# A change to a kernel

A Trainium2 kernel in raw Bass. Each change is traced through the code before it is run; then its result is given, and at the end why.

## The inputs

From the reference program:

~~~python
kernel_name = 'mk_adj_resnorm_d4_adj_r2_343e44'
~~~

The reference program's inputs, by name, type and shape:

~~~text
x: float32 [32, 256, 384]
adj: bool [32, 256, 256]
L0_gnn_W: float32 [12, 384, 32]
L0_gnn_b: float32 [32]
L0_gnn_w_src: float32 [12, 32, 1]
L0_gnn_w_dst: float32 [12, 32, 1]
L0_gnn_H_w: float32 [384, 384]
L0_gnn_H_b: float32 [384]
L1_gnn_Wq: float32 [384, 384]
L1_gnn_bq: float32 [384]
L1_gnn_Wk: float32 [384, 384]
L1_gnn_bk: float32 [384]
L1_gnn_Wv: float32 [384, 384]
L1_gnn_bv: float32 [384]
L1_gnn_Wf: float32 [384, 384]
L1_gnn_bf: float32 [384]
L2_gnn_W: float32 [12, 384, 32]
L2_gnn_b: float32 [32]
L2_gnn_w_src: float32 [12, 32, 1]
L2_gnn_w_dst: float32 [12, 32, 1]
L2_gnn_H_w: float32 [384, 384]
L2_gnn_H_b: float32 [384]
L3_gnn_W: float32 [12, 384, 32]
L3_gnn_b: float32 [32]
L3_gnn_w_src: float32 [12, 32, 1]
L3_gnn_w_dst: float32 [12, 32, 1]
L3_gnn_H_w: float32 [384, 384]
L3_gnn_H_b: float32 [384]
~~~

## The kernel

This version passes the check below. Parts that the changes do not touch are left out, as marked.

~~~python
import concourse.bass as bass
from concourse import mybir
from contextlib import ExitStack
P = 128
WSCALE = 64.0
EPS = 1e-5
NEG = 9.0e15
class Graph:
    def __init__(self, pairs, layer, half, parity):
        self.pairs, self.layer, self.half, self.p = pairs, layer, half, parity
        self.s = half * 2 + parity
    def moved(self, halves, parity):
# ... lines 13 to 15 left out
        elif isinstance(half, int) and half == self.pairs:
# ... lines 17 to 22 left out
    def before(self):
        return self.moved(-1, self.p)
# ... lines 25 to 31 left out
    def __init__(self, sem, graphs, layers, per=1):
        self.sem, self.graphs, self.layers, self.per = sem, graphs, layers, per
    def at(self, graph, k=None):
        base = sum(self.per * self.graphs for layer in self.layers if layer < graph.layer)
        if graph.layer not in self.layers:
            return base
        value = graph.s * self.per + (base + (self.per if k is None else k))
        return max(value, 0) if isinstance(value, int) else value
# ... lines 40 to 44 left out
    def at(self, graph):
        if graph.layer < 0:
            return 0
        return graph.half * 16 + (graph.layer * 16 * (self.graphs // 2) + 16)
def residual_graph_layers(nc, a, out):
# ... lines 50 to 60 left out
    LAYERS, ATT = 4, 1
    GATS = tuple(layer for layer in range(LAYERS) if layer != ATT)
# ... lines 63 to 69 left out
    with ctx:
# ... lines 71 to 100 left out
        eps_whole = sb("eps_whole", [P, NT])
        eps_half = sb("eps_half", [P, NT])
# ... lines 103 to 125 left out
        buf_c = sb("buf_c", [P, 2 * NT * C])
# ... lines 127 to 195 left out
        def normalise_factors(graph, eps):
            nc.gpsimd.wait_ge(mv_ready.sem, mv_ready.at(graph))
            nc.gpsimd.tensor_tensor(var_eps[:, :], mean_var[:, :, 1], eps, ALU.add).then_inc(veps_ready.sem, 1)
            nc.gpsimd.wait_ge(veps_ready.sem, veps_ready.at(graph))
            nc.gpsimd.tensor_tensor(rstd[:, :], var_eps[:, :], minus_half[:, :], ALU.pow)\
                .then_inc(rstd_ready.sem, 1)
            nc.gpsimd.wait_ge(rstd_ready.sem, rstd_ready.at(graph))
            nc.gpsimd.tensor_tensor(mean_rstd[:, :], mean_var[:, :, 0], rstd[:, :], ALU.mult)\
                .then_inc(mr_ready.sem, 1)
            nc.gpsimd.wait_ge(mr_ready.sem, mr_ready.at(graph))
            nc.gpsimd.tensor_tensor(shift[:, :], mean_rstd[:, :], minus_one[:, :], ALU.mult)\
                .then_inc(shift_ready.sem, 1)
        def normalise_apply(graph):
            nc.scalar.wait_ge(shift_ready.sem, shift_ready.at(graph))
            nc.scalar.wait_ge(saved.of(graph), saved.at(graph.before()))
            for t in range(NT):
                nc.scalar.activation(x_out[:, graph.p, t, :], y[:, t, :], ACT.Identity, bias=shift[:, t:t + 1],
                                     scale=rstd[:, t:t + 1]).then_inc(normed.sem, 1)
# ... lines 214 to 258 left out
        gate_ps_ready = Signal(sem("gate_ps_ready"), B, GATS, NT)
        gate_t_ready = Signal(sem("gate_t_ready"), B, GATS)
# ... lines 261 to 269 left out
        delta_ready = Signal(sem("delta_ready"), B, GATS)
        gated_ready = Signal(sem("gated_ready"), B, GATS)
# ... lines 272 to 377 left out
        def load_x(sp, g):
# ... lines 379 to 381 left out
            sp.wait_ge(xt_ready.sem, xt_ready.at(g.before()))
            src = x_dram[g.s] if g.layer == 0 else x_all[:, g.s]
            sp.dma_start(x_in[:, g.p], src).then_inc(x_loaded.of(g), 16)
        def load_res(sp, g):
            sp.wait_ge(y_ready.sem, y_ready.at(g.before()))
# ... lines 387 to 395 left out
        END = graph(LAYERS - 1, B // 2 - 1, 1)
        def exists(g):
            return 0 <= g.layer < LAYERS
        def is_gat(g):
            return g.layer in GATS
        def is_att(g):
            return g.layer == ATT
# ... lines 403 to 414 left out
        with nc.Block() as block:
# ... lines 416 to 431 left out
            def _(pool):
# ... lines 433 to 436 left out
                nc.gpsimd.memset(eps_whole[:, :], EPS)
                nc.gpsimd.memset(eps_half[:, :], EPS / 4)
# ... lines 439 to 453 left out
        with nc.Block() as block:
            @block.sync
            def _(sp):
                def step(g):
                    ahead = g.next().next()
                    if exists(ahead):
                        load_x(sp, ahead)
                    load_res(sp, g)
                    if exists(g.prev()):
# ... lines 463 to 473 left out
                store(sp, END)
                sp.wait_ge(saved.of(END.prev()), saved.at(END.prev()))
                sp.wait_ge(saved.of(END), saved.at(END))
            @block.tensor
            def _(pe):
# ... lines 479 to 550 left out
                def gat_step(g):
                    n, ahead = g.next(), g.next().next()
                    for j in range(PAIRS):
                        if exists(n):
                            if j < NT:
                                values(n, j)
                            elif j == 2:
                                transpose_th(n)
                            elif j == 3:
                                scores(n)
                            elif j == 5:
# ... lines 562 to 564 left out
                                if exists(ahead):
# ... lines 566 to 570 left out
                        if exists(n):
# ... lines 572 to 574 left out
                            elif j == 5:
# ... lines 576 to 633 left out
                def att_step(g):
                    n, b, ahead = g.next(), g.prev(), g.next().next()
                    for h in range(MH):
# ... lines 637 to 641 left out
                        if h == 1 and is_att(b):
# ... lines 643 to 654 left out
                        if h in (4, 5) and is_att(b):
# ... lines 656 to 676 left out
                def gat_to_att(g):
                    n, ahead = g.next(), g.next().next()
                    for j in range(PAIRS):
# ... lines 680 to 685 left out
                        elif j == 2:
# ... lines 687 to 689 left out
                        elif j == 4:
                            project_k(n, range(KC))
                        elif j == 5:
# ... lines 693 to 699 left out
                def att_to_gat(g):
                    n, b, ahead = g.next(), g.prev(), g.next().next()
                    for h in range(MH):
# ... lines 703 to 707 left out
                        elif h == 1:
                            transpose_att(b)
                        elif h == 2:
                            pe.wait_ge(attlo_ready.sem, attlo_ready.at(b))
                            transpose_th(n)
                        elif h == 3:
                            scores(n)
                        elif h == 4:
                            pe.wait_ge(h_sb_ready.sem, h_sb_ready.at(n))
                            project_out(b, 0)
                            project_out(b, 1)
                        elif h == 5:
                            transpose_scores(n)
                        attend(g, h)
                        if h + 2 < MH:
                            score(g, h + 2)
                    pe.wait_ge(y_ready.sem, y_ready.at(b))
                    gate(n, 0)
                    broadcast_dmax(n)
                    gate(n, 1)
                    pe.wait_ge(drel_ready.sem, drel_ready.at(n))
                    transpose_att(g)
                    pe.wait_ge(pt_lo_ready.sem, pt_lo_ready.at(g))
                    broadcast_s(n, 0)
                    broadcast_s(n, 1)
                    pe.wait_ge(gate_t_ready.sem, gate_t_ready.at(n))
                    pe.wait_ge(attlo_ready.sem, attlo_ready.at(g))
                    transpose_x(ahead)
                    project_out(g, 0)
                    project_out(g, 1)
                    pe.wait_ge(y_ready.sem, y_ready.at(g))
                for layer in range(LAYERS):
                    if layer == ATT:
                        pipeline(pe, layer, att_step, att_step, att_to_gat)
                    else:
                        pipeline(pe, layer, first if layer == 0 else gat_step, gat_step,
                                 gat_to_att if layer + 1 == ATT else gat_step)
            @block.scalar
            def _(act):
                def load_mask(g):
                    if is_att(g.before()):
                        act.wait_ge(negm_ready.sem, negm_ready.at(g.before()))
                    else:
                        act.wait_ge(w_ready.sem, w_ready.at(g.before()))
                    src = adjT_dram if is_gat(g) else adj_dram
                    act.dma_start(mask[:, g.p], src[g.s]).then_inc(mask_loaded.of(g), 16)
                def split_hi(g):
                    act.wait_ge(xt_ready.sem, xt_ready.at(g))
                    if is_att(g.before()):
                        act.wait_ge(k_ps_ready.sem, k_ps_ready.at(g.before()))
                        act.wait_ge(v_ps_ready.sem, v_ps_ready.at(g.before()))
                    else:
                        act.wait_ge(gate_ps_ready.sem, gate_ps_ready.at(g.before()))
                    nc.scalar.activation(x_hi[:, g.p], tr_ps, ACT.Copy).then_inc(hi_ready.sem, 1)
                def tanh_h(g):
                    act.wait_ge(h_ready.sem, h_ready.at(g))
                    nc.scalar.activation(th, ps_h[:, :, 0:C], ACT.Tanh, scale=1.0 / WSCALE).then_inc(th_ready.sem, 1)
                def keep_thT(g):
                    act.wait_ge(tht_ready.sem, tht_ready.at(g))
                    nc.scalar.activation(thT, tr_ps, ACT.Copy).then_inc(tht_sb_ready.sem, 1)
                def keep_h(g):
                    act.wait_ge(hb_ready.sem, hb_ready.at(g))
                    act.wait_ge(vals_ready.sem, vals_ready.at(g.prev()))
                    act.wait_ge(gvals_ready.sem, gvals_ready.at(g.prev()))
                    nc.scalar.activation(h_sb[:, :, :, 0:E], ps_h[:, :, 0:C].rearrange("p t (h e) -> p t h e", e=E), ACT.Copy)\
                        .then_inc(h_sb_ready.sem, 1)
                def exp_gd(g):
                    act.wait_ge(drel_ready.sem, drel_ready.at(g))
                    nc.scalar.activation(D[:, :, :], below[:, :, :], ACT.Exp, scale=-0.2)
                    nc.scalar.activation(G[:, :, :], below[:, :, :], ACT.Exp, scale=-0.8)
                    nc.scalar.activation(b_node[:, g.p], above[:, :, :], ACT.Exp, scale=-0.8).then_inc(gd_ready.sem, 1)
                def negate_adj(g):
                    act.wait_ge(mask_loaded.of(g), mask_loaded.at(g))
                    nc.scalar.activation(neg_adj[:, g.p], mask[:, g.p], ACT.Copy, scale=-1.0)\
                        .then_inc(neg_adj_ready.sem, 1)
                def keep_vals_hi(g):
                    act.wait_ge(v_scaled.sem, v_scaled.at(g))
                    nc.scalar.activation(vals[g.p][:, 0, :, :, 0:EV], h_sb[:, :, :, :], ACT.Copy)\
                        .then_inc(vals_hi.sem, 1)
                def keep_gvals_hi(g):
                    act.wait_ge(gv_scaled.sem, gv_scaled.at(g))
                    nc.scalar.activation(vals[g.p][:, 0, :, :, EV:2 * EV], gvals, ACT.Copy).then_inc(gvals_hi.sem, 1)
                def gate_tanh(g):
                    act.wait_ge(gate_ps_ready.sem, gate_ps_ready.at(g))
                    nc.scalar.activation(gate4[:, g.p], ps_h[:, :, 0:C], ACT.Tanh, scale=0.5 / WSCALE)\
                        .then_inc(gate_t_ready.sem, 1)
                def gate_scale(g):
                    act.wait_ge(gate_t_ready.sem, gate_t_ready.at(g))
                    nc.scalar.activation(gate4[:, g.p], gate4[:, g.p], ACT.Copy, scale=0.25, bias=0.25)\
                        .then_inc(gate_ready.sem, 1)
                def exp_z(g):
                    act.wait_ge(z_ready.sem, z_ready.at(g))
                    act.wait_ge(y_ready.sem, y_ready.at(g.prev()))
                    nc.scalar.activation(z_exp, z_flat, ACT.Exp).then_inc(zexp_ready.sem, 1)
                def gat_step(g):
                    n, b, ahead = g.next(), g.prev(), g.next().next()
                    if exists(n):
                        load_mask(n)
                    if is_gat(b):
                        exp_z(b)
                    if prepares_next(g):
                        for which in (WV, WF) if g.layer + 1 == ATT else (W, H):
                            split_weights_hi(act, g.layer + 1, which)
                    if exists(n):
                        tanh_h(n)
# ... lines 813 to 829 stand in the diff
                        last = nc.scalar.activation(qT[:, g.p, e, :], qk_ps[:, e, :], ACT.Identity,
                                                    bias=bias_col[:, 0, e:e + 1], scale=1.0 / (WSCALE * DH ** 0.5))
                    last.then_inc(q_ready.sem, 1)
                def keep_v_hi(g):
                    act.wait_ge(v_ps_ready.sem, v_ps_ready.at(g))
                    src = ps_h[:, :, 0:C].rearrange("p t (h e) -> p t h e", e=DH)
                    nc.scalar.activation(v_sb[g.p][:, 0, :, :, 0:DH], src, ACT.Copy, scale=1.0 / WSCALE)\
                        .then_inc(v_hi_ready.sem, 1)
                def exp_scores(g, h):
                    act.wait_ge(max_ready.sem, max_ready.at(g, h + 1))
                    act.wait_ge(pt_ps_ready.sem, pt_ps_ready.at(g, h - 1))
                    for t in range(NT):
                        last = nc.scalar.activation(probs[:, h % 2, t, :], ps_b[:, h % 2, t * N:(t + 1) * N],
                                                    ACT.Exp, bias=row_max[:, h % 2, t:t + 1])
                    last.then_inc(p_ready.sem, 1)
                def keep_probsT_hi(g, h):
                    act.wait_ge(pt_ps_ready.sem, pt_ps_ready.at(g, h + 1))
                    act.wait_ge(att_ps_ready.sem, att_ps_ready.at(g, h - 1))
                    nc.scalar.activation(probsT[h % 2][:, 0].rearrange("p t q -> p (t q)"), ps_b[:, h % 2, :],
                                         ACT.Copy).then_inc(pt_hi_ready.sem, 1)
                def att_split_hi(g):
                    act.wait_ge(attT_ready.sem, attT_ready.at(g))
                    act.wait_ge(out_ready.sem, out_ready.at(g.prev()))
                    nc.scalar.activation(att_hi[:, :, :], tr_ps, ACT.Copy).then_inc(atthi_ready.sem, 1)
                def att_step(g):
                    n, b, ahead = g.next(), g.prev(), g.next().next()
                    load_mask(n)
                    keep_probsT_hi(g, 0)
                    exp_scores(g, 1)
                    if is_att(b):
                        normalise_apply(b.prev())
                    else:
                        act.wait_ge(gated_ready.sem, gated_ready.at(b))
                    keep_q(n)
                    keep_probsT_hi(g, 1)
                    exp_scores(g, 2)
                    if is_att(b):
                        att_split_hi(b)
                    keep_probsT_hi(g, 2)
                    exp_scores(g, 3)
                    keep_probsT_hi(g, 3)
                    exp_scores(g, 4)
                    keep_v_hi(n)
                    keep_probsT_hi(g, 4)
                    exp_scores(g, 5)
                    split_hi(ahead)
                    if n.ends_layer():
                        act.wait_ge(v_ps_ready.sem, v_ps_ready.at(n))
                        split_weights_hi(act, n.layer + 1, W)
                        split_weights_hi(act, n.layer + 1, H)
                    keep_probsT_hi(g, 5)
                    exp_scores(n, 0)
                def first(g):
                    if g.layer == 0:
                        load_mask(g)
                        split_hi(g)
                        tanh_h(g)
                        keep_thT(g)
                        keep_h(g)
                        negate_adj(g)
                        exp_gd(g)
                        keep_vals_hi(g)
                        gate_tanh(g)
                        split_hi(g.next())
                        keep_gvals_hi(g)
                        gate_scale(g)
                    gat_step(g)
                def gat_to_att(g):
                    n, b, ahead = g.next(), g.prev(), g.next().next()
                    load_mask(n)
                    exp_z(b)
                    act.wait_ge(gate_ps_ready.sem, gate_ps_ready.at(g))
                    split_weights_hi(act, ATT, WQ)
                    split_weights_hi(act, ATT, WK)
                    keep_v_hi(n)
                    act.wait_ge(gated_ready.sem, gated_ready.at(b))
                    act.wait_ge(rows_ready, ATT + 1)
                    keep_q(n)
                    normalise_apply(b)
                    split_hi(ahead)
                    exp_z(g)
                    exp_scores(n, 0)
                def att_to_gat(g):
                    n, b, ahead = g.next(), g.prev(), g.next().next()
                    load_mask(n)
                    keep_probsT_hi(g, 0)
                    exp_scores(g, 1)
                    normalise_apply(b.prev())
                    keep_probsT_hi(g, 1)
                    exp_scores(g, 2)
                    att_split_hi(b)
                    act.wait_ge(attT_ready.sem, attT_ready.at(b))
                    tanh_h(n)
                    keep_probsT_hi(g, 2)
                    exp_scores(g, 3)
                    keep_thT(n)
                    keep_h(n)
                    keep_probsT_hi(g, 3)
                    exp_scores(g, 4)
# ... lines 929 to 935 stand in the diff
                    keep_gvals_hi(n)
                    act.wait_ge(gvals_ready.sem, gvals_ready.at(n))
                    att_split_hi(g)
                    split_hi(ahead)
# ... lines 940 to 945 stand in the diff
                    else:
                        pipeline(act, layer, first, gat_step, gat_to_att if layer + 1 == ATT else gat_step)
                exp_z(END)
                normalise_apply(END)
            @block.vector
            def _(dve):
                def split_lo(g):
                    dve.wait_ge(hi_ready.sem, hi_ready.at(g))
                    nc.vector.tensor_tensor(x_lo[:, g.p], tr_ps, x_hi[:, g.p], ALU.subtract)\
                        .then_inc(lo_ready.sem, 1)
                def keep_scores(g):
                    dve.wait_ge(sd_ps_ready.sem, sd_ps_ready.at(g))
                    nc.vector.tensor_copy(sd[:, :, :], sd_ps).then_inc(sd_ready.sem, 1)
                def max_targets(g):
                    dve.wait_ge(sdt_ready.sem, sdt_ready.at(g))
                    nc.vector.tensor_reduce(d_max[:, :], dT_ps, AX.X, ALU.max).then_inc(dmax_ready.sem, 1)
                    dve.wait_ge(dmax_ready.sem, dmax_ready.at(g))
                    nc.vector.tensor_scalar(s_pos[:, :], sT_ps, d_max[:, 0:1], 0.0, ALU.add, ALU.max)\
                        .then_inc(spos_ready.sem, 1)
                    nc.vector.tensor_scalar(d_max_diag[:, :], ident[0:HEADS, 0:HEADS], d_max[:, 0:1], None, ALU.mult)\
                        .then_inc(diag_ready.sem, 1)
                def split_s(g):
                    part = lambda q: s_parts[32 * q:32 * q + HEADS, g.p, :]
                    dve.wait_ge(spos_ready.sem, spos_ready.at(g))
                    nc.vector.tensor_copy(part(0), s_pos[:, :]).then_inc(s_hi_ready.sem, 1)
                    dve.wait_ge(s_hi_ready.sem, s_hi_ready.at(g))
                    nc.vector.tensor_tensor(part(1), s_pos[:, :], part(0), ALU.subtract).then_inc(parts_ready.sem, 1)
                def relative_scores(g):
                    dve.wait_ge(dmax_ps_ready.sem, dmax_ps_ready.at(g))
                    m = dmax_ps.rearrange("p (o h) -> p o h", o=1).to_broadcast([P, NT, HEADS])
                    nc.vector.tensor_tensor(above[:, :, :], sd[:, :, 0:HEADS], m, ALU.add).then_inc(above_ready.sem, 1)
                    nc.vector.tensor_tensor(below[:, :, :], m, sd[:, :, HEADS:2 * HEADS], ALU.subtract)
                    dve.wait_ge(above_ready.sem, above_ready.at(g))
                    nc.vector.tensor_scalar(above[:, :, :], above[:, :, :], 0.0, None, ALU.max)\
                        .then_inc(drel_ready.sem, 1)
                def weights(g, j):
                    if j == 0:
                        dve.wait_ge(mask_loaded.of(g), mask_loaded.at(g))
                        dve.wait_ge(drel_ready.sem, drel_ready.at(g))
                    dve.wait_ge(bcast_ready.sem, bcast_ready.at(g, j + 1))
                    for i in range(2):
                        h = 2 * j + i
                        dve.wait_ge(summed.sem, summed.at(g, h - NW + 1))
                        for m in range(NT):
                            last = nc.vector.scalar_tensor_tensor(
                                w_att[:, h % NW, m, :], ps_b[:, j % 2, i * N:(i + 1) * N], below[:, m, h:h + 1],
                                mask[:, g.p, m, :], op0=ALU.is_lt, op1=ALU.mult)
                        last.then_inc(w_ready.sem, 1)
                def keep_vals_lo(g):
                    dve.wait_ge(vals_hi.sem, vals_hi.at(g))
                    nc.vector.tensor_tensor(vals[g.p][:, 1, :, :, 0:EV], h_sb[:, :, :, :],
                                            vals[g.p][:, 0, :, :, 0:EV], ALU.subtract).then_inc(vals_ready.sem, 1)
                def weigh_half(g, half):
                    heads = slice(half * HALF, (half + 1) * HALF)
                    b = b_node[:, g.p, :, heads].rearrange("p t (h o) -> p t h o", o=1).to_broadcast([P, NT, HALF, EV])
                    dve.wait_ge(summed.sem, summed.at(g, (half + 1) * HALF))
                    if half == 0:
                        dve.wait_ge(tht_ready.sem, tht_ready.at(g.next()))
                    nc.vector.tensor_tensor(weighed[:, :, heads, :], sums[:, :, :, 0, :], b, ALU.mult)\
                        .then_inc(half_scaled.sem, 1)
                    dve.wait_ge(half_scaled.sem, half_scaled.at(g, half + 1))
                    nc.vector.tensor_tensor(weighed[:, :, heads, :], weighed[:, :, heads, :], sums[:, :, :, 1, :],
                                            ALU.subtract).then_inc(half_read.sem, 1)
                def gat_divide(g):
                    weigh_half(g, 1)
                    r = rden[:, :, :].rearrange("p t (h o) -> p t h o", o=1)
                    dve.wait_ge(half_read.sem, half_read.at(g))
                    nc.vector.reciprocal(r, weighed[:, :, :, E:EV]).then_inc(rden_ready.sem, 1)
                    dve.wait_ge(rden_ready.sem, rden_ready.at(g))
                    dve.wait_ge(gated_ready.sem, gated_ready.at(g.prev()))
                    nc.vector.tensor_tensor(z, weighed[:, :, :, 0:E], r.to_broadcast([P, NT, HEADS, E]), ALU.mult)\
                        .then_inc(z_ready.sem, 1)
                def elu(g):
                    dve.wait_ge(zexp_ready.sem, zexp_ready.at(g))
                    nc.vector.tensor_scalar(z_flat, z_flat, 0.0, -1.0, ALU.max, ALU.add).then_inc(zpos_ready.sem, 1)
                    dve.wait_ge(zpos_ready.sem, zpos_ready.at(g))
                    nc.vector.scalar_tensor_tensor(z_exp, z_exp, 1.0, z_flat, op0=ALU.min, op1=ALU.add)\
                        .then_inc(elu_ready.sem, 1)
                def normalise_rows(g):
                    normalise_stats(g)
                    settle(g)
                    normalise_moments(g)
                def gat_step(g):
                    n, b, ahead = g.next(), g.prev(), g.next().next()
                    if is_gat(b):
                        gat_divide(b)
                    weights(g, 1)
                    if is_gat(b):
                        elu(b)
                    for j in range(2, 5):
                        weights(g, j)
                        if j == 3:
                            weigh_half(g, 0)
                        if prepares_next(g) and j < 4:
                            which = ((WV, WF) if g.layer + 1 == ATT else (W, H))[j - 2]
# ... lines 1041 to 1059 stand in the diff
                    nc.vector.tensor_scalar(neg_mask[g.p], mask[:, g.p], -1.0, NEG, ALU.add, ALU.mult)\
                        .then_inc(negm_ready.sem, 1)
                def keep_k(g):
                    dve.wait_ge(k_ps_ready.sem, k_ps_ready.at(g))
                    for e in range(KC):
                        last = nc.vector.tensor_scalar(kT[g.p][:, e, :], qk_ps[:, e, :], 1.0 / WSCALE,
                                                       bias_col[:, 1, e:e + 1], ALU.mult, ALU.add)
                    last.then_inc(k_ready.sem, 1)
                def max_scores(g, h):
                    dve.wait_ge(s_ready.sem, s_ready.at(g, h + 1))
                    dve.wait_ge(p_ready.sem, p_ready.at(g, h - 1))
                    nc.vector.tensor_reduce(row_max[:, h % 2, :], ps_b[:, h % 2, :].rearrange("p (t k) -> p t k", t=NT),
                                            AX.X, ALU.max, negate=True).then_inc(max_ready.sem, 1)
                def keep_probsT_lo(g, h):
                    dve.wait_ge(pt_hi_ready.sem, pt_hi_ready.at(g, h + 1))
                    nc.vector.tensor_tensor(probsT[h % 2][:, 1].rearrange("p t q -> p (t q)"), ps_b[:, h % 2, :],
                                            probsT[h % 2][:, 0].rearrange("p t q -> p (t q)"), ALU.subtract)\
                        .then_inc(pt_lo_ready.sem, 1)
                def keep_v_lo(g):
                    dve.wait_ge(v_hi_ready.sem, v_hi_ready.at(g))
                    nc.vector.scalar_tensor_tensor(v_sb[g.p][:, 1, :, :, 0:DH],
                                                   ps_h[:, :, 0:C].rearrange("p t (h e) -> p t h e", e=DH),
                                                   1.0 / WSCALE, v_sb[g.p][:, 0, :, :, 0:DH],
                                                   op0=ALU.mult, op1=ALU.subtract).then_inc(v_ready.sem, 1)
                def att_divide(g):
                    dve.wait_ge(att_ps_ready.sem, att_ps_ready.at(g))
                    dve.wait_ge(attT_ready.sem, attT_ready.at(g.prev()))
                    o = ps_o[:, :, 0:MH * DV].rearrange("p t (h e) -> p t h e", e=DV)
                    r = rden[:, :, 0:MH].rearrange("p t (h o) -> p t h o", o=1)
                    nc.vector.reciprocal(r, o[:, :, :, DH:DV]).then_inc(mden_ready.sem, 1)
                    dve.wait_ge(mden_ready.sem, mden_ready.at(g))
                    nc.vector.tensor_tensor(att, o[:, :, :, 0:DH], r.to_broadcast([P, NT, MH, DH]), ALU.mult)\
                        .then_inc(att_ready.sem, 1)
                def att_split_lo(g):
                    dve.wait_ge(atthi_ready.sem, atthi_ready.at(g))
                    nc.vector.tensor_tensor(att_lo[:, :, :], tr_ps, att_hi[:, :, :], ALU.subtract)\
                        .then_inc(attlo_ready.sem, 1)
                def add_residual(g):
                    dve.wait_ge(out_ready.sem, out_ready.at(g))
                    dve.wait_ge(res_loaded.of(g), res_loaded.at(g))
                    dve.wait_ge(normed.sem, normed.at(g.prev()))
                    nc.vector.scalar_tensor_tensor(y[:, :, :], ps_h[:, :, 0:C], 1.0 / WSCALE, x_res[:, g.p],
                                                   op0=ALU.mult, op1=ALU.add).then_inc(y_ready.sem, 1)
                def ones_column(g):
                    nc.vector.memset(v_sb[g.p][:, 0, :, :, DH:DV], 1.0)
                    nc.vector.memset(v_sb[g.p][:, 1, :, :, DH:DV], 0.0)
                def att_step(g):
                    n, b, ahead = g.next(), g.prev(), g.next().next()
                    if is_att(b):
                        att_divide(b)
                    keep_probsT_lo(g, 0)
                    max_scores(g, 2)
                    if is_att(b):
                        negate_mask(n)
                    keep_probsT_lo(g, 1)
                    if is_att(b):
                        att_split_lo(b)
                    max_scores(g, 3)
                    keep_probsT_lo(g, 2)
                    if not is_att(b):
                        normalise_rows(b)
                        negate_mask(n)
                    keep_k(n)
                    max_scores(g, 4)
                    if prepares_next(g):
                        prepare_rows(dve, g.layer + 1)
                    keep_probsT_lo(g, 3)
                    keep_v_lo(n)
                    max_scores(g, 5)
                    keep_probsT_lo(g, 4)
                    split_lo(ahead)
                    if n.ends_layer():
                        dve.wait_ge(v_ps_ready.sem, v_ps_ready.at(n))
                        split_weights_lo(dve, n.layer + 1, W)
                    max_scores(n, 0)
                    keep_probsT_lo(g, 5)
                    if is_att(b):
                        add_residual(b)
                        normalise_stats(b)
                    max_scores(n, 1)
                    if is_att(b):
# ... lines 1141 to 1144 left out
                def first(g):
                    if g.layer == 0:
                        split_lo(g)
                        keep_scores(g)
                        max_targets(g)
                        split_s(g)
                        relative_scores(g)
                        weights(g, 0)
                        keep_vals_lo(g)
                        split_lo(g.next())
                    gat_step(g)
                def gat_to_att(g):
                    n, b, ahead = g.next(), g.prev(), g.next().next()
                    gat_divide(b)
                    ones_column(n)
                    weights(g, 1)
                    elu(b)
                    dve.wait_ge(gate_ps_ready.sem, gate_ps_ready.at(g))
                    split_weights_lo(dve, ATT, WQ)
                    split_weights_lo(dve, ATT, WK)
                    keep_v_lo(n)
                    for j in range(2, 5):
                        weights(g, j)
                        if j == 3:
                            weigh_half(g, 0)
                    normalise_rows(b)
                    dve.wait_ge(gvals_ready.sem, gvals_ready.at(g))
                    weights(g, 5)
                    keep_k(n)
                    negate_mask(n)
                    split_lo(ahead)
                    gat_divide(g)
                    max_scores(n, 0)
                    max_scores(n, 1)
                    elu(g)
                    ones_column(ahead)
                def att_to_gat(g):
                    n, b, ahead = g.next(), g.prev(), g.next().next()
                    att_divide(b)
                    keep_probsT_lo(g, 0)
                    max_scores(g, 2)
                    keep_probsT_lo(g, 1)
                    att_split_lo(b)
                    max_scores(g, 3)
                    keep_probsT_lo(g, 2)
                    max_scores(g, 4)
                    keep_probsT_lo(g, 3)
                    keep_scores(n)
                    max_scores(g, 5)
                    keep_probsT_lo(g, 4)
                    keep_probsT_lo(g, 5)
                    add_residual(b)
                    normalise_rows(b)
                    max_targets(n)
                    split_s(n)
                    dve.wait_ge(tht_ready.sem, tht_ready.at(n))
                    att_divide(g)
                    relative_scores(n)
                    dve.wait_ge(pt_ps_ready.sem, pt_ps_ready.at(g))
                    weights(n, 0)
                    keep_vals_lo(n)
                    att_split_lo(g)
                    add_residual(g)
                    split_lo(ahead)
                for layer in range(LAYERS):
                    if layer == ATT:
                        pipeline(dve, layer, att_step, att_step, att_to_gat)
                    else:
                        pipeline(dve, layer, first, gat_step, gat_to_att if layer + 1 == ATT else gat_step)
                gat_divide(END)
                elu(END)
                normalise_rows(END)
            @block.gpsimd
            def _(pool):
                def gat_back(g):
                    pool.wait_ge(res_loaded.of(g), res_loaded.at(g))
                    pool.wait_ge(elu_ready.sem, elu_ready.at(g))
                    nc.gpsimd.tensor_tensor(z_flat, z_exp, x_res[:, g.p], ALU.subtract)\
                        .then_inc(delta_ready.sem, 1)
                    pool.wait_ge(gate_ready.sem, gate_ready.at(g))
                    pool.wait_ge(delta_ready.sem, delta_ready.at(g))
                    nc.gpsimd.tensor_tensor(z_exp, z_flat, gate4[:, g.p], ALU.mult)\
                        .then_inc(gated_ready.sem, 1)
# ... lines 1228 to 1234 stand in the diff
                    d = D[:, :, :].rearrange("p t (h o) -> p t h o", o=1)
                    gg = G[:, :, :].rearrange("p t (h o) -> p t h o", o=1)
                    nc.gpsimd.tensor_tensor(h_sb[:, :, :, E:EV], d, wscale[:, :, :, :], ALU.mult)\
                        .then_inc(d64_ready.sem, 1)
                    nc.gpsimd.tensor_tensor(h_sb[:, :, :, 0:E], h_sb[:, :, :, 0:E],
                                            d.to_broadcast([P, NT, HEADS, E]), ALU.mult).then_inc(v_scaled.sem, 1)
                    pool.wait_ge(v_scaled.sem, v_scaled.at(g))
                    pool.wait_ge(d64_ready.sem, d64_ready.at(g))
                    if is_att(g.prev()):
# ... lines 1244 to 1249 stand in the diff
                                            vals[g.p][:, 0, :, :, EV:2 * EV], ALU.subtract).then_inc(gvals_ready.sem, 1)
                def step(g):
# ... lines 1252 to 1268 stand in the diff
            "L3_gnn_w_src", "L3_gnn_w_dst", "L3_gnn_H_w", "L3_gnn_H_b"]
def kernel(**inputs):
    import numpy as np
    import concourse.bacc as bacc
    from concourse import mybir as _mybir
    from concourse.bass_utils import run_bass_kernel_spmd
    arrays = {"x": np.asarray(inputs["x"])}
    adj = np.asarray(inputs["adj"])
    arrays["adj"] = adj
    arrays["adjT"] = adj.transpose(0, 2, 1)
    for name in _WEIGHTS:
        w = np.asarray(inputs[name])
        if name.endswith("gnn_W"):
            w = w.transpose(1, 0, 2).reshape(w.shape[1], -1)
        elif name.endswith("H_w"):
            w = w.T
        elif name.endswith(("w_src", "w_dst")):
            w = w.reshape(-1, 128).T
            name = name.replace("w_", "w")
        elif name.endswith(("bq", "bk")):
            w = w.reshape(-1, 128).T
        arrays[name] = w
    heads, e, chunks = 12, 32, 3
    p = np.arange(128)
    arrays["c_ident"] = np.eye(128, dtype=np.float32)
    arrays["c_head_of"] = np.stack([((k * 128 + p)[:, None] // e == np.arange(heads)[None]) for k in range(chunks)],
                                   axis=1).astype(np.float32)
    arrays["c_part_of"] = (p[:64, None] % 32 == np.arange(heads)[None]).astype(np.float32)
    arrays["c_row_pq"] = np.array([[0, 1, 1, 0], [1, -1, 1, 0], [0, 1, 0, 1], [1, -1, 0, 1]], np.float32)
    nc = bacc.Bacc("TRN2", target_bir_lowering=False, num_devices=1)
    args, ins = {}, {}
    for name, v in arrays.items():
        v = np.ascontiguousarray(v)
        ins[f"in_{name}"] = v
        args[name] = nc.dram_tensor(f"in_{name}", v.shape, _mybir.dt.from_np(v.dtype), kind="ExternalInput").ap()
    out = nc.dram_tensor("out_x", arrays["x"].shape, _mybir.dt.float32, kind="ExternalOutput").ap()
    residual_graph_layers(nc, args, out)
    r = run_bass_kernel_spmd(nc, [ins], core_ids=[0])
    return r.results[0]["out_x"]
~~~

## The check

Each version is built for the chip and then run in the instruction-level simulator with its race detector on. The run must end, and the outputs must be finite and agree with the reference within bounds. A version can fail by a data race, a semaphore race, a deadlock, NaN or inf, wrong values, a read of memory that it has not written, or a refusal by the build. The simulator fills memory that was never written with NaN and refuses most reads of bytes that still belong to an earlier tile.

## Change 1, to the kernel above

~~~diff
--- before.py
+++ after.py
@@ -813,17 +813,17 @@
                         keep_thT(n)
                         keep_h(n)
                         negate_adj(n)
-                    if exists(b):
-                        normalise_apply(b)
                     if exists(n):
                         exp_gd(n)
-                        keep_vals_hi(n)
                         gate_tanh(n)
                     if exists(ahead):
                         split_hi(ahead)
                     if exists(n):
+                        keep_vals_hi(n)
                         keep_gvals_hi(n)
                         gate_scale(n)
+                    if exists(b):
+                        normalise_apply(b)
                 def keep_q(g):
                     act.wait_ge(q_ps_ready.sem, q_ps_ready.at(g))
                     for e in range(KC):
@@ -929,7 +929,6 @@
                     keep_probsT_hi(g, 4)
                     exp_scores(g, 5)
                     keep_probsT_hi(g, 5)
-                    normalise_apply(b)
                     exp_gd(n)
                     keep_vals_hi(n)
                     gate_tanh(n)
@@ -940,6 +939,7 @@
                     act.wait_ge(att_ps_ready.sem, att_ps_ready.at(g))
                     negate_adj(n)
                     gate_scale(n)
+                    normalise_apply(b)
                 for layer in range(LAYERS):
                     if layer == ATT:
                         pipeline(act, layer, att_step, att_step, att_to_gat)
@@ -1041,19 +1041,21 @@
                             split_weights_lo(dve, g.layer + 1, which)
                     if exists(n):
                         keep_scores(n)
-                    if exists(b):
-                        normalise_rows(b)
                     weights(g, 5)
                     if exists(n):
                         max_targets(n)
                         split_s(n)
                         relative_scores(n)
+                    if exists(b):
+                        normalise_rows(b)
+                    if exists(n):
                         if prepares_next(g):
                             prepare_rows(dve, g.layer + 1)
                         weights(n, 0)
-                        keep_vals_lo(n)
                     if exists(ahead):
                         split_lo(ahead)
+                    if exists(n):
+                        keep_vals_lo(n)
                 def negate_mask(g):
                     dve.wait_ge(mask_loaded.of(g), mask_loaded.at(g))
                     dve.wait_ge(s_ready.sem, s_ready.at(g.before()))
@@ -1228,7 +1230,6 @@
                     pool.wait_ge(gated_ready.sem, gated_ready.at(g))
                     pool.wait_ge(normed.sem, normed.at(g.prev()))
                     nc.gpsimd.tensor_tensor(y[:, :, :], z_exp, x_res[:, g.p], ALU.add).then_inc(y_ready.sem, 1)
-                    normalise_factors(g, eps_half[:, :])
                 def scale_values(g):
                     pool.wait_ge(gd_ready.sem, gd_ready.at(g))
                     pool.wait_ge(h_sb_ready.sem, h_sb_ready.at(g))
@@ -1244,6 +1245,7 @@
                         pool.wait_ge(out_ready.sem, out_ready.at(g.prev().prev()))
                     nc.gpsimd.tensor_tensor(gvals, h_sb[:, :, :, :], gg.to_broadcast([P, NT, HEADS, EV]), ALU.mult)\
                         .then_inc(gv_scaled.sem, 1)
+                def keep_gvals_lo(g):
                     pool.wait_ge(gvals_hi.sem, gvals_hi.at(g))
                     pool.wait_ge(gv_scaled.sem, gv_scaled.at(g))
                     nc.gpsimd.tensor_tensor(vals[g.p][:, 1, :, :, EV:2 * EV], gvals,
@@ -1252,17 +1254,21 @@
                     n, b = g.next(), g.prev()
                     if is_gat(b):
                         gat_back(b)
-                    elif is_att(b):
-                        normalise_factors(b, eps_whole[:, :])
                     if exists(n) and is_gat(n):
                         scale_values(n)
+                    if exists(b):
+                        normalise_factors(b, eps_half[:, :] if is_gat(b) else eps_whole[:, :])
+                    if exists(n) and is_gat(n):
+                        keep_gvals_lo(n)
                 def first(g):
                     if g.layer == 0:
                         scale_values(g)
+                        keep_gvals_lo(g)
                     step(g)
                 for layer in range(LAYERS):
                     pipeline(pool, layer, first, step, step)
                 gat_back(END)
+                normalise_factors(END, eps_half[:, :])
 _WEIGHTS = ["L0_gnn_W", "L0_gnn_b", "L0_gnn_w_src", "L0_gnn_w_dst", "L0_gnn_H_w", "L0_gnn_H_b", "L1_gnn_Wq",
             "L1_gnn_bq", "L1_gnn_Wk", "L1_gnn_bk", "L1_gnn_Wv", "L1_gnn_bv", "L1_gnn_Wf", "L1_gnn_bf", "L2_gnn_W",
             "L2_gnn_b", "L2_gnn_w_src", "L2_gnn_w_dst", "L2_gnn_H_w", "L2_gnn_H_b", "L3_gnn_W", "L3_gnn_b",
~~~

### Trace

1. Hunks in order.
- ACT `gat_step`: `normalise_apply(b)` moves from before `exp_gd(n)` to the end; `keep_vals_hi(n)` moves behind `gate_tanh(n)` and `split_hi(ahead)`. Touches `x_out`, `y`, `gate4`, `vals`, `tr_ps`, `shift_ready`, `normed`.
- ACT `att_to_gat`: `normalise_apply(b)` moves to the end.
- DVE `gat_step`: `normalise_rows(b)` moves behind `relative_scores(n)`; `keep_vals_lo(n)` behind `split_lo(ahead)`.
- Pool: `normalise_factors` leaves `gat_back`; `keep_gvals_lo` is split off `scale_values`; the step becomes `gat_back(b)`, `scale_values(n)`, `normalise_factors(b)`, `keep_gvals_lo(n)`; `first` and the tail follow.

2. Are the Pool counts kept? `if exists(b)` covers GAT and attention graphs, once each, with `eps_half` for GAT and `eps_whole` for attention. END gets `gat_back(END)` then `normalise_factors(END, ...)`. The first graph gets `scale_values` plus `keep_gvals_lo`. `shift_ready` still rises once per graph, so this closes.

3. Does a GAT step deadlock? Pool `scale_values(n)` waits `gd_ready(n)`; ACT `exp_gd(n)` waits `drel_ready(n)`; DVE gives that in `relative_scores(n)`, now ahead of `normalise_rows(b)`. Pool then gets `mv_ready(b)`, as DVE needs only Pool's `y_ready(b)` from `gat_back(b)`. ACT's `keep_gvals_hi` needs `gv_scaled`, issued before `normalise_factors`. ACT then takes `shift_ready(b)`. The next step's `gat_back(g)` waits `normed(b)`. No cycle in printed lines.

4. `att_to_gat`: DVE's last `add_residual(g)` waits `normed` of `b`, now last on ACT. ACT before it needs `gvals_ready(n)` (Pool after `mv_ready(b)`, from DVE's earlier `normalise_rows(b)`), `attT_ready(g)`, the transposed `ahead`, `att_ps_ready(g)` and the gate. PE reaches `transpose_x(ahead)` through `attlo_ready(g)`, which precedes `add_residual(g)`. It closes. `y` is safe by that same `normed` wait.

5. Is `rstd` or `shift` overwritten while ACT reads it for `b.prev()`? For a GAT `b`, `gat_back` has `pool.wait_ge(normed.sem, normed.at(g.prev()))` before the factors. For attention, `mv_ready(b)` follows `add_residual(b)`, which has the same wait. Closed.

6. `gvals` and `h_sb`: `keep_gvals_lo(g)` waits `gvals_hi(g)` before the next `scale_values`, and `keep_h(n)` waits `vals_ready` and `gvals_ready` of `g`. `vals[n.p]` was last read by PE for `b`; `exp_z(b)` waits `z_ready(b)`, behind DVE's `summed` waits. Closed for GAT.

7. What else did the removed position of `normalise_apply(b)` order? `gate_tanh(n)` writes `gate4[:, g.p]` at n's parity. With g = graph 1 of layer 0, b = 0 and n = 2: both parity 0. Pool's `gat_back(0)` reads `gate4[:, g.p]` of parity 0 in `tensor_tensor(z_exp, z_flat, gate4[:, g.p], ALU.mult)`, in this same step. Before, ACT waited `shift_ready(0)` first, which Pool gives only after that multiply.

8. Is another order left? ACT before `gate_tanh(2)` now: `exp_z(0)` waits `z_ready(0)` and an older `y_ready`; `tanh_h(2)` waits `h_ready(2)` and `keep_thT(2)` waits `tht_ready(2)`; `keep_h(2)` waits `hb_ready(2)`, `vals_ready(1)` and `gvals_ready(1)`, the last of which Pool issued one step before `gat_back(0)`; `load_mask` and `negate_adj` wait the mask and `w_ready`; `exp_gd(2)` waits `drel_ready(2)`. Previously DVE's `normalise_rows(0)`, which needs `y_ready(0)`, stood before `relative_scores(2)`; now it stands after. `keep_vals_hi(2)` waits `v_scaled(2)`, which follows the multiply on Pool, yet it too moved behind `gate_tanh`.

9. `gate_tanh` itself waits `gate_ps_ready(2)` from PE. PE's GAT-step lines and `gate` are partly left out. In `att_to_gat` there is a `pe.wait_ge(y_ready.sem, y_ready.at(b))` before `gate(n, 0)`, where `project_out(b)` precedes it; whether `gat_step` has such a wait is not visible. The printed DVE and ACT producers feeding `gate` carry none. The Trainium skill's overview says engines run in parallel and synchronize only through semaphores, so issue timing gives no order.

10. A middle trip repeats this: g = 2i, b and n both odd. In END's step n does not exist. In `att_to_gat`, parity 0's last gate reader is a layer 0 graph long finished; no fault there.

11. The printed lines leave ACT's write of `gate4[n.p]` unordered with Pool's read of `gate4[b.p]`. Both are SBUF accesses on different engines, first met in the first layer. Deadlock and counting close. Only an unseen wait, such as one of PE on `y_ready` or `gated_ready`, could save it. The forecast is a data race on `gate4`.

Verdict before the run: it fails with a data race (chance of passing: 21 in 100).

### Result

The version failed with a data race.

~~~text
RaceCondition: Single-core race (core 0)
WRITE(buf_c) without proper synchronization with prior op READ(buf_c) which is Pool instruction #22, but this WRITE is only synchronized with Pool instructions through #20.
Prior Instruction I-13251 :  PL TensorTensor wait:S[delta_ready]>=1 out=[dt.float32@buf_d_set+768:[[1536, 128], [1, 768]]] in=[dt.float32@buf_d_set:[[1536, 128], [1, 768]], dt.float32@buf_c_set:[[1536, 128], [1, 768]]] op=AluOpType.mult  update:S[gated_ready]++1
Current Instruction I-8440 : ACT Activation wait:S[gate_ps_ready]>=6 out=[dt.float32@buf_c_set:[[1536, 128], [1, 768]]] in=[dt.float32@ps_h_set:[[1024, 128], [512, 2], [1, 384]], 0, 0.0078125, 0] func=ActivationFunctionType.Tanh  update:S[gate_t_ready]++1
~~~

## Trying a fix

Steps 7 and 8 found it. The prior READ, `delta_ready` >= 1, is Pool's multiply for graph 0, instruction #22; the current WRITE, `gate_ps_ready` >= 6, is `gate_tanh` for graph 2. ACT knows Pool only through #20. It needs `gated_ready` of `g.before()`, parity's previous reader.

~~~diff
--- before.py
+++ after.py
@@ -790,4 +790,5 @@
                 def gate_tanh(g):
                     act.wait_ge(gate_ps_ready.sem, gate_ps_ready.at(g))
+                    act.wait_ge(gated_ready.sem, gated_ready.at(g.before()))
                     nc.scalar.activation(gate4[:, g.p], ps_h[:, :, 0:C], ACT.Tanh, scale=0.5 / WSCALE)\
                         .then_inc(gate_t_ready.sem, 1)
~~~

The count is complete only after Pool's multiply has read that half of `gate4`. Pool runs `gat_back(b)` before `scale_values(n)`, and its inputs `elu_ready(b)` and `gate_ready(b)` come earlier, so no printed cycle appears. The first graphs wait for 0, and after attention the count is that of layer 0. The main risk is a second lost order in left-out PE lines or in shared buffers. Chance of passing: 79 in 100.

The patched version passed the check.

The run confirms that the printed program, with the added wait, has no race, deadlock or wrong value in the simulator; the patched version was not run on a chip. The patch cures the fault: the Tanh waits for the multiply that last read its half of `gate4`. It gives up the overlap of those two instructions and keeps every move. For the first graph of each parity in layers 0 and 2 the wait is already met.

## Why change 1 failed

The Trainium skill's architecture page says that engines run in parallel and synchronize only through semaphores, so a write to a reused half of a buffer must be ordered after its last reader on another engine, by its own wait or through other waits. Before the change the `shift_ready` wait in `normalise_apply(b)` gave it: the Pool factors stood in `gat_back(b)` behind its wait on `gated_ready(b)`. A chip could multiply part of graph 0 by graph 2's unscaled tanh (not run).

The trace in hindsight. The forecast was right, and by the real cause. Steps 7 and 8 decided it: the shared parity, the lost `shift_ready` wait, and the other ACT waits that end before the multiply in `gat_back(0)`.

Step 9 rested on left-out PE lines. The result settles that doubt: no unseen wait on `y_ready` or `gated_ready` ordered the pair. Steps 3 and 8 took `normalise_rows` to need `y_ready(b)`, which is not printed. The finding of no deadlock in steps 3 and 4 is supported by the patched version, which keeps the moved order and passes in the simulator. The trace named no second fault, and the patched version showed none.

To carry over. When a block with a wait is moved later on an engine's queue, list the later accesses that the wait ordered by accident, here the write to `gate4` through `shift_ready`. Check that each is still ordered after the access it conflicts with, by its own wait or through other waits.
